# Ordering of weight cuts, down-projection staging and stores in the gate-and-up stage of the fused transformer layer

A Trainium2 kernel in raw Bass, reviewed for correctness before it was run.

## The reference

~~~python
import numpy as np
import jax
import jax.numpy as jnp
def _softmax(x, axis=-1):
    return jax.nn.softmax(x, axis=axis)
def _gelu(x):
    return jax.nn.gelu(x, approximate=True)
def _silu(x):
    return jax.nn.silu(x)
def _sigmoid(x):
    return jax.nn.sigmoid(x)
def _layernorm(x, axis=-1, eps=1e-05):
    m = jnp.mean(x, axis=axis, keepdims=True)
    v = jnp.var(x, axis=axis, keepdims=True)
    return (x - m) / jnp.sqrt(v + eps)
def _scatter_add(tgt, idx, src, axis=0):
    return tgt.at[idx].add(src)
def _segment_sum(src, seg, n):
    return jax.ops.segment_sum(src, seg, n)
kernel_name = 'mk_sandwich_d1_jaxref_r4_d31c33'
def setup_inputs(seed: int=0):
    np.random.seed(seed)
    _w = jnp.asarray
    def _L0_attn_setup():
        import jax, jax.numpy as jnp
        import numpy as np
        B, T, D = (1, 512, 1024)
        H, G = (32, 8)
        HD = D // H
        REP = H // G
        KV_DIM = 2 * HD * G
        key = jax.random.key(seed)
        k0, k1, k2, k3 = jax.random.split(key, 4)
        x = jax.random.normal(k0, (B, T, D), dtype=jnp.float32)
        Wq = jax.random.normal(k1, (D, D), dtype=jnp.float32) * 0.02
        Wkv = jax.random.normal(k2, (D, KV_DIM), dtype=jnp.float32) * 0.02
        Wo = jax.random.normal(k3, (D, D), dtype=jnp.float32) * 0.02
        bo = jnp.zeros((D,), dtype=jnp.float32)
        return {'x': x, 'Wq': Wq, 'Wkv': Wkv, 'Wo': Wo, 'bo': bo}
    _L0_attn_in = _L0_attn_setup()
    def _L0_ffn_setup():
        import jax, jax.numpy as jnp
        import numpy as np
        GROUP = 64
        def dequantize(W_q, scale, zero):
            out, half = W_q.shape
            hi = W_q >> 4 & 15
            lo = W_q & 15
            w = jnp.stack([hi, lo], axis=-1).reshape(out, half * 2).astype(scale.dtype)
            w = w.reshape(out, -1, GROUP)
            w = (w - zero[:, :, None]) * scale[:, :, None]
            return w.reshape(out, half * 2)
        key = jax.random.key(seed)
        ks = jax.random.split(key, 10)
        hidden, inter = (1024, 2752)
        B, S = (4, 256)
        x = jax.random.normal(ks[0], (B, S, hidden), dtype=jnp.float32)
        gate_Wq = jax.random.randint(ks[1], (inter, hidden // 2), 0, 64, dtype=jnp.int32)
        up_Wq = jax.random.randint(ks[2], (inter, hidden // 2), 0, 64, dtype=jnp.int32)
        down_Wq = jax.random.randint(ks[3], (hidden, inter // 2), 0, 64, dtype=jnp.int32)
        gate_scale = jax.random.uniform(ks[4], (inter, hidden // GROUP)) * 0.01 + 0.0001
        gate_zero = jax.random.uniform(ks[5], (inter, hidden // GROUP)) * 15.0
        up_scale = jax.random.uniform(ks[6], (inter, hidden // GROUP)) * 0.01 + 0.0001
        up_zero = jax.random.uniform(ks[7], (inter, hidden // GROUP)) * 15.0
        down_scale = jax.random.uniform(ks[8], (hidden, inter // GROUP)) * 0.01 + 0.0001
        down_zero = jax.random.uniform(ks[9], (hidden, inter // GROUP)) * 15.0
        return {'x': x, 'gate_Wq': gate_Wq, 'up_Wq': up_Wq, 'down_Wq': down_Wq, 'gate_scale': gate_scale, 'gate_zero': gate_zero, 'up_scale': up_scale, 'up_zero': up_zero, 'down_scale': down_scale, 'down_zero': down_zero}
    _L0_ffn_in = _L0_ffn_setup()
    _d = {'L0_attn_x': _L0_attn_in['x'], 'L0_attn_Wq': _L0_attn_in['Wq'], 'L0_attn_Wkv': _L0_attn_in['Wkv'], 'L0_attn_Wo': _L0_attn_in['Wo'], 'L0_attn_bo': _L0_attn_in['bo'], 'L0_ffn_gate_Wq': _L0_ffn_in['gate_Wq'], 'L0_ffn_up_Wq': _L0_ffn_in['up_Wq'], 'L0_ffn_down_Wq': _L0_ffn_in['down_Wq'], 'L0_ffn_gate_scale': _L0_ffn_in['gate_scale'], 'L0_ffn_gate_zero': _L0_ffn_in['gate_zero'], 'L0_ffn_up_scale': _L0_ffn_in['up_scale'], 'L0_ffn_up_zero': _L0_ffn_in['up_zero'], 'L0_ffn_down_scale': _L0_ffn_in['down_scale'], 'L0_ffn_down_zero': _L0_ffn_in['down_zero']}
    _x0 = _d['L0_attn_x']
    _d['L0_attn_x'] = jax.random.normal(jax.random.fold_in(jax.random.key(seed), 1), (1, 2048, 1024), dtype=_x0.dtype)
    del _x0
    return _d
def reference(L0_attn_x, L0_attn_Wq, L0_attn_Wkv, L0_attn_Wo, L0_attn_bo, L0_ffn_gate_Wq, L0_ffn_up_Wq, L0_ffn_down_Wq, L0_ffn_gate_scale, L0_ffn_gate_zero, L0_ffn_up_scale, L0_ffn_up_zero, L0_ffn_down_scale, L0_ffn_down_zero):
    def _L0_attn_ref(x, Wq, Wkv, Wo, bo):
        import jax, jax.numpy as jnp
        import numpy as np
        B, T, D = (1, 512, 1024)
        H, G = (32, 8)
        HD = D // H
        REP = H // G
        KV_DIM = 2 * HD * G
        b, t, d = x.shape
        q = jnp.dot(x, Wq).reshape(b, t, H, HD).transpose(0, 2, 1, 3)
        kv = jnp.dot(x, Wkv).reshape(b, t, G, 2, HD).transpose(2, 3, 0, 1, 4)
        k, v = (kv[:, 0], kv[:, 1])
        k = jnp.broadcast_to(k[:, :, None], (G, b, REP, t, HD)).reshape(b, H, t, HD)
        v = jnp.broadcast_to(v[:, :, None], (G, b, REP, t, HD)).reshape(b, H, t, HD)
        scores = jnp.einsum('bhqd,bhkd->bhqk', q, k)
        causal = jnp.triu(jnp.ones((t, t), dtype=bool), 1)
        scores = jnp.where(causal[None, None], -jnp.inf, scores)
        weights = jax.nn.softmax(scores * (1.0 / HD ** 0.5), axis=-1)
        ctx = jnp.einsum('bhqk,bhkd->bhqd', weights, v)
        ctx = ctx.transpose(0, 2, 1, 3).reshape(b, t, d)
        return jnp.dot(ctx, Wo) + bo
    def _L0_ffn_ref(x, gate_Wq, up_Wq, down_Wq, gate_scale, gate_zero, up_scale, up_zero, down_scale, down_zero):
        import jax, jax.numpy as jnp
        import numpy as np
        GROUP = 64
        def dequantize(W_q, scale, zero):
            out, half = W_q.shape
            hi = W_q >> 4 & 15
            lo = W_q & 15
            w = jnp.stack([hi, lo], axis=-1).reshape(out, half * 2).astype(scale.dtype)
            w = w.reshape(out, -1, GROUP)
            w = (w - zero[:, :, None]) * scale[:, :, None]
            return w.reshape(out, half * 2)
        Wg = dequantize(gate_Wq, gate_scale, gate_zero)
        Wu = dequantize(up_Wq, up_scale, up_zero)
        Wd = dequantize(down_Wq, down_scale, down_zero)
        g = jnp.einsum('bsh,ih->bsi', x, Wg)
        u = jnp.einsum('bsh,ih->bsi', x, Wu)
        h = jax.nn.silu(g) * u
        return jnp.einsum('bsi,hi->bsh', h, Wd)
    x = L0_attn_x
    x = x + _layernorm(_L0_attn_ref(_layernorm(x, axis=-1), L0_attn_Wq, L0_attn_Wkv, L0_attn_Wo, L0_attn_bo), axis=-1)
    x = x + _layernorm(_L0_ffn_ref(_layernorm(x, axis=-1), L0_ffn_gate_Wq, L0_ffn_up_Wq, L0_ffn_down_Wq, L0_ffn_gate_scale, L0_ffn_gate_zero, L0_ffn_up_scale, L0_ffn_up_zero, L0_ffn_down_scale, L0_ffn_down_zero), axis=-1)
    return x
_drawn_inputs = setup_inputs
def setup_inputs(seed=0):
    import zlib
    import numpy as np
    out = dict(_drawn_inputs(seed))
    spreads = {'L0_attn_bo': (0.0, 0.1)}
    factors = {}
    for name, (base, spread) in spreads.items():
        noise = np.random.default_rng([zlib.crc32(name.encode()), seed]).standard_normal(out[name].shape)
        drawn = base * np.exp(spread * noise) if base else spread * noise
        out[name] = jnp.asarray(drawn.astype(out[name].dtype))
    for name, factor in factors.items():
        out[name] = (out[name] * factor).astype(out[name].dtype)
    return out
~~~

## The kernel before

This version failed with a data race:

~~~text
RaceCondition: Single-core race (core 0)
READ(e_w_hi) without proper synchronization with prior op WRITE(e_w_hi) which is Activation instruction #1395, but this READ is only synchronized with Activation instructions through #1383.
Prior Instruction I-24688 : ACT Activation wait:S[e_scaled]>=13 out=[dt.float16@e_w_hi_set+1024:[[7168, 128], [1, 1024]]] in=[dt.float32@e_w_set+1024:[[2048, 128], [1, 1024]], 0, 256, 0] func=ActivationFunctionType.Copy  update:S[e_cut_hi]++1
Current Instruction I-18999 :  PE Matmult wait:S[e_silu_done]>=14 out=[dt.float32@e_ps_set+2560:[[4096, 128], [1, 512]]] in=[dt.float16@x2_hi_set+512:[[16384, 128], [1, 512]], dt.float16@e_w_hi_set+1024:[[7168, 128], [1, 128]]] start_tensor_calc=True stop_tensor_calc=False tile_size=(128, 128) tile_position=(0, 0) 
~~~

Parts that the change does not touch are left out, as marked.

~~~python
from contextlib import ExitStack
import concourse.bass as bass
from concourse import mybir
P = 128
BANK = 512
F32, F16, BF16, I32 = mybir.dt.float32, mybir.dt.float16, mybir.dt.bfloat16, mybir.dt.int32
ALU = mybir.AluOpType
ACT = mybir.ActivationFunctionType
AX = mybir.AxisListType
EPS = 1e-5
HEADS, GROUPS = 32, 8
QGROUP = 64
XS = 16.0
WS = 1024.0
QS = 16.0
CS = 64.0
HS = 16.0
MS = QS * QS
MASKED = -1.0e30
LEAST = -3.0e38
def build_constants(nc, ident, identb, causal, ones, sem):
    zeroed, made = sem("consts_zeroed"), sem("consts_made")
# ... lines 23 to 35 left out
class RowNorm:
    def __init__(self, nc, ctx, sem, name, in_scale, out_scale):
        self.nc = nc
        self.keep, self.root_scale = in_scale ** -2, (in_scale / out_scale) ** 2
        sb = lambda n, s: ctx.enter_context(nc.sbuf_tensor(f"{name}_{n}", s, F32))
# ... lines 41 to 70 left out
def project_qk(nc, x, wq, wkv, ident, x_hi, x_lo, w_hi, w_lo, wv_hi, wv_lo, qk_hi, qk_lo, sem):
    T, D = x.shape
    KC = D // P
    QK = qk_hi.shape[0]
    NB, TILES, COLS = T // BANK, BANK // P, QK // P
    VC = wv_hi.shape[2]
    RING = 5
    WBUF = 4
    assert COLS == 2 * RING
    TURN_AFTER = {2: 0, 4: 1, 7: 2, 8: 3}
    NORM_AFTER = {0: 0, 4: 1}
# ... lines 82 to 89 left out
    with ExitStack() as ctx:
        sb = lambda n, s, d=F32: ctx.enter_context(nc.sbuf_tensor("b_" + n, s, d))
        X, XN = sb("x", [P, TILES, D]), sb("xn", [P, TILES, D])
        W = sb("w", [P, WBUF, D + 2 * VC])
        HI, LO = sb("hi", [P, RING, BANK], F16), sb("lo", [P, RING, BANK], F16)
        norm = RowNorm(nc, ctx, sem, "b_norm", 1.0, XS)
        XT = ctx.enter_context(nc.psum_tensor("b_xt", [P, KC * P], F32))
        PS = ctx.enter_context(nc.psum_tensor("b_ps", [P, RING, BANK], F32))
# ... lines 98 to 244 left out
def attend(nc, x_hi, x_lo, wv_hi, wv_lo, qk_hi, qk_lo, v_sb, ident, identb, causal, ones, c_hi, c_lo, sem):
    T = qk_hi.shape[1]
    D = c_hi.shape[1] * P
    HD = D // HEADS
    NT, NB, REP = T // P, T // BANK, HEADS // GROUPS
    TPB = BANK // P
    STACK = 3 * HD
    RING = 5
    HALF = BANK // 2
    exp_scale = float(HD) ** -0.5 / MS
    VC = wv_hi.shape[2]
# ... lines 256 to 264 left out
    STEPS = len(steps)
# ... lines 266 to 275 left out
    VISITS = len(visits)
    assert sorted((t, u) for parts in visits for t, u, _, _ in parts) == [
        (t, u) for t in range(NT) for u in range(t // TPB + 1)]
    LEAD = 17
# ... lines 280 to 295 left out
    SUMS = len(sums)
# ... lines 297 to 317 left out
    EARLY = NT // 4
    with ExitStack() as ctx:
        sb = lambda n, s, d=F32: ctx.enter_context(nc.sbuf_tensor("c_" + n, s, d))
        ps = lambda n, s, d=F32: ctx.enter_context(nc.psum_tensor("c_" + n, s, d))
        Q, K = sb("q", [STACK + 1, 2, NB, REP, BANK], F16), sb("k", [STACK + 1, 2, T], F16)
        QH, KH = sb("qh", [P, 2, T], F16), sb("kh", [P, 2, T], F16)
        PROB = sb("prob", [P, RING * REP, BANK])
        MAXES, NEGMAX = sb("maxes", [P, 2, NB, REP, TPB, NB]), sb("negmax", [P, TPB * REP])
        MROW = sb("mrow", [TPB * REP, P], F16)
        C, R, CN = sb("c", [P, 2, BANK]), sb("r", [P, BANK]), sb("cn", [P, BANK])
        ST, RT = sb("st", [P, BANK]), sb("rt", [P, BANK // HD])
        S1 = ps("s1", [P, REP, BANK])
        S2 = ps("s2", [P, 2, BANK])
        CTX, SUM = ps("ctx", [P, BANK]), ps("sum", [P, BANK])
# ... lines 332 to 381 left out
        def _(pe):
# ... lines 383 to 460 left out
            def half_value_tile(i, half):
                if half == 0 and i >= 2:
                    pe.wait_ge(v_done, i - 1)
                KC = x_hi.shape[1]
# ... lines 465 to 549 left out
        def _(dve):
            def visit(g, v):
                for half in range(2):
                    heads = slice(2 * half, 2 * half + 2)
                    dve.wait_ge(unit_done, 2 * (VISITS * g + v) + half + 1)
                    for t, u, w, at in visits[v]:
                        last = nc.vector.tensor_reduce(MAXES[:, g % 2, t // TPB, heads, t % TPB, u],
                                                       S1[:, heads, at:at + w], AX.X, ALU.max)
                    last.then_inc(maxed, 1)
            def join_maxima(g, b):
# ... lines 560 to 563 left out
                nc.vector.tensor_reduce(NEGMAX[:, :], MAXES[:, g % 2, b, :, :, 0:b + 1]
                                        .rearrange("p h t u -> p (h t) u"),
                                        AX.X, ALU.max, negate=True).then_inc(max_done, 1)
            def write_maxima(g, b):
                n = NB * g + b
                if n:
                    dve.wait_ge(max_stored, 16 * n)
                dve.wait_ge(turn_done, n + 1)
                nc.vector.tensor_scalar(MROW[:, :], S1[0:TPB * REP, 0, 0:P], 1.0 / MS, None, ALU.mult
                                        ).then_inc(row_written, 1)
            def ahead_of(g, v):
# ... lines 575 to 598 left out
            for g in range(GROUPS):
                for s in range(STEPS):
                    for b in range(NB):
                        i = s - last_of[b] - 3
                        if 0 <= i < 2:
                            invert_piece(g, b, i)
                        elif g and 0 <= i + STEPS < 2:
                            invert_piece(g - 1, b, i + STEPS)
                    if s in turn_in and g + turn_in[s][0] < GROUPS:
                        write_maxima(g + turn_in[s][0], turn_in[s][1])
                    ahead, v = visit_in.get(s, (GROUPS, 0))
                    if g + ahead < GROUPS:
                        visit(g + ahead, v)
# ... lines 612 to 617 left out
        def _(pool):
# ... lines 619 to 647 left out
            for g in range(GROUPS):
                for a, c in pairs:
                    b = steps[a][0]
                    if a == first_of[b]:
                        for earlier, of in cut_at.get(b, []):
                            if g + earlier >= 0:
                                cut_context(g + earlier, of)
                    add_pair(g, a, c)
            cut_context(GROUPS - 1, NB - 2)
            cut_context(GROUPS - 1, NB - 1)
def project_context(nc, c_hi, c_lo, wo, bo, x, x1_dram, ident, x2_hi, x2_lo, sem):
    KC, T = c_hi.shape[1], c_hi.shape[2]
    D = KC * P
    PAIRS = T // P // 2
# ... lines 662 to 666 left out
    with ExitStack() as ctx:
        sb = lambda n, s, d=F32: ctx.enter_context(nc.sbuf_tensor("d_" + n, s, d))
        WO, BO = sb("wo", [P, 2, D]), sb("bo", [P, D])
# ... lines 670 to 673 left out
        YP = ctx.enter_context(nc.psum_tensor("d_yp", [P, 2, D], F32))
        XT = ctx.enter_context(nc.psum_tensor("d_xt", [P, 2, D], F32))
# ... lines 676 to 700 left out
        def _(pe):
            def product_chunk(i, s, k):
                ch, cl = (c[:, k, tokens(i, s)] for c in (c_hi, c_lo))
                for stat, w, a, z in ((ch, wo_hi, 1, 0), (ch, wo_lo, 0, 0), (cl, wo_hi, 0, 1)):
                    for n in range(0, D, BANK):
                        last = nc.tensor.matmul(YP[:, s, n:n + BANK], stat, w[:, k, n:n + BANK],
                                                start=(k == 0 and a == 1), stop=(k == KC - 1 and z == 1))
                return last
            def product(i, s):
# ... lines 710 to 735 left out
        def _(dve):
# ... lines 737 to 745 left out
            def body(i, first=False, last=False):
                read_product(i, 1)
                y_norm.on_vector(dve, i, lambda s: dve.wait_ge(y_read, 2 * i + s + 1),
                                 lambda s: Y[:, s, :], lambda s: Y[:, s, :], y_normed)
                if not first:
                    cut_turned(i - 1)
                if not last:
                    dve.wait_ge(x1_done, 2 * i + 1)
                    read_product(i + 1, 0)
# ... lines 755 to 786 left out
        def _(pool):
            def residual(i, first):
                for s in range(2):
                    if not first:
                        pool.wait_ge(x1_stored[s], 16 * i)
                    pool.wait_ge(x_loaded[s], 16 * i + 16)
# ... lines 793 to 797 left out
def gate_and_up(nc, x2_hi, x2_lo, quantised, wd_hi, wd_lo, h_hi, h_lo, sem):
    KC, T = x2_hi.shape[1], x2_hi.shape[2]
    D = KC * P
    NB = T // BANK
    inter = quantised[0][0].shape[1]
    FULL, REST = inter // P, inter % P
    RUN = QGROUP // 2
    JC = D // 2 // P
    assert FULL % 4 == 1 and REST == QGROUP and NB == 4 and D == 2 * BANK and JC == 4
    GATE, UP, DOWN = range(3)
    GS = WS / 4
    in_scale = 1.0 / (XS * GS)
    PLAIN = 5
    pairs = [("gate", 0), ("up", 0), ("rest", FULL), ("gate", 2), ("up", 2)]
    pairs += [(kind, c) for c in range(4, FULL - 1, 2) for kind in ("gate", "up")] + [("both", FULL - 1)]
    PAIRS = len(pairs)
# ... lines 814 to 816 left out
    def tasks_of(q):
        role_, c = pairs[q]
        if role_ == "both":
            return [(GATE, c), (UP, c)]
        return [(None, c)] if role_ == "rest" else [(("gate", "up").index(role_), c + i) for i in range(2)]
    downs = [(m, half) for m in range(FULL // 2 + 2) for half in range(2)]
    tasks = [(0, i) + task for i, task in enumerate(tasks_of(0))]
    AT_START = len(tasks)
    beside, task_no, down_in = {}, {(0, i): i for i in range(AT_START)}, {}
    def put(u, task):
        beside.setdefault(u, []).append(len(tasks))
        tasks.append(task)
    for u in units:
        q, p = u
        if q + 1 < PAIRS and p < len(tasks_of(q + 1)):
            task_no[q + 1, p] = len(tasks)
            put(u, (q + 1, p) + tasks_of(q + 1)[p])
        places = [1] if p == 0 and q + 1 < PAIRS and q != PLAIN else [0, 1] if q + 1 == PAIRS else []
        for place in places:
            number = sum(1 for t in tasks if t[2] == DOWN)
            if number < len(downs):
                down_in.setdefault(u, []).append(number)
                put(u, (None, place, DOWN, number))
    assert sum(1 for t in tasks if t[2] == DOWN) == len(downs)
    unit_of = {k: u for u, ks in beside.items() for k in ks}
    down_task = [k for k, t in enumerate(tasks) if t[2] == DOWN]
    def fast(q):
        return q >= PLAIN
# ... lines 845 to 856 left out
    def joins(q):
        return ["U2", "U3", "22", "U4", "11", "21", "12"] if fast(q) else []
    def weight_cuts(q):
        return ["W1"] if role(q) == "rest" else ["W1", "S", "W2"] if fast(q) else ["W1", "W2"]
    def numbered(names):
        return {key: n + 1 for n, key in enumerate((q, p, name) for q, p in units for name in names(q))}
    product_no, silu_no, h_no, join_no = (numbered(f) for f in (products, silus, hs, joins))
    copy_no = {u: n + 1 for n, u in enumerate(u for u in units if fast(u[0]))}
    cut_no = {key: n + 1 for n, key in enumerate((q, name) for q in range(PAIRS) for name in weight_cuts(q))}
    def sums_before(q):
        return 4 * (q - PLAIN)
    bank_of = {key: (n - 1) % 8 for key, n in product_no.items()}
    def last_reader(u, name):
        q, _ = u
        if not fast(q):
            return ("silu", silu_no[u + (name,)]) if role(q) == "gate" else ("h", h_no[u + (name,)])
        if name == "P1":
# ... lines 874 to 882 left out
    for u in units:
        q, p = u
        for name in silus(q):
            silu_waits[u + (name,)] = slot_user.get((p, silu_slot(name)))
        for name in hs(q):
            slot_user[p, silu_slot(silu_of(q, name)[1])] = h_no[u + (name,)]
# ... lines 889 to 892 left out
    def rows_of_words(task):
        _, _, kind, at = task
        if kind != DOWN or downs[at][0] < FULL // 2:
            return P, 2
        return (P, 1) if downs[at][0] == FULL // 2 else (REST, 1)
# ... lines 898 to 909 left out
    def copies(task):
        _, _, kind, at = task
        return 3 * len(down_loads(at)) if kind == DOWN else 3 if kind is not None else 2 * (1 + 2 * P // RUN)
    def loaded_by(k):
        return 16 * sum(copies(tasks[i]) for i in range(k % 2, k + 1, 2))
    made_beside = {(0, 0): [(0, 0)], (0, 1): [(0, 1)], (1, 0): [(0, 2)], (1, 1): [(0, 3)], (2, 0): [], (2, 1): [],
                   (3, 0): [(1, 0), (1, 1)], (3, 1): [(1, 2), (1, 3)]}
    T_MADE = 3 * 2 * JC
    raw_loaded = [sem(f"e_raw_loaded{s}") for s in range(2)]
    unpacked, shifted, scaled, summed = (sem(f"e_{n}") for n in ("unpacked", "shifted", "scaled", "summed"))
    cut_hi, cut_lo = sem("e_cut_hi"), sem("e_cut_lo")
    down_hi, down_lo, down_hi_stored, down_lo_stored = (
        sem(f"e_down_{n}") for n in ("hi", "lo", "hi_stored", "lo_stored"))
    product, copied, joined, silu_done = (sem(f"e_{n}") for n in ("product", "copied", "joined", "silu_done"))
# ... lines 924 to 928 left out
    with ExitStack() as ctx:
        sb = lambda n, s, d=F32: ctx.enter_context(nc.sbuf_tensor("e_" + n, s, d))
        RAW, NIBBLES = sb("raw", [P, 2, BANK], I32), sb("nibbles", [P, 2, BANK], I32)
        ZEROS, SCALES = sb("zeros", [P, 2, BANK]), sb("scales", [P, 2, BANK])
        W, S = sb("w", [P, 2, 2, BANK]), sb("s", [P, 3, BANK])
        w_hi, w_lo = (sb(n, [P, 2, 7, BANK], F16) for n in ("w_hi", "w_lo"))
        t_hi, t_lo = (sb(n, [P, 2, 3, JC, BANK], F16) for n in ("t_hi", "t_lo"))
        SUMS = sb("sums", [P, 3, BANK])
        DH, DL = sb("dh", [P, 2, BANK], F16), sb("dl", [P, 2, BANK], F16)
        SILU, H = sb("silu", [P, 2, 4, BANK]), sb("h", [P, 2, BANK])
        HH, HL = sb("hh", [P, 2, BANK], F16), sb("hl", [P, 2, BANK], F16)
        PS = ctx.enter_context(nc.psum_tensor("e_ps", [P, 8, BANK], F32))
# ... lines 941 to 972 left out
        def tile_of(u, name):
            if not fast(u[0]):
                return bank(u, name), product, product_no[u + (name,)]
            return summed_in(u, name), joined, join_no[u + (name,)]
        @block.sync
        def _(sp):
            def load(k):
                slot = k % 2
                if k >= 2:
                    sp.wait_ge(scaled, k - 1)
                _, _, kind, at = tasks[k]
                if kind == DOWN:
                    words, scales, zeros = quantised[DOWN]
                    half = downs[at][1]
                    cols = slice(half * BANK, (half + 1) * BANK)
                    for first, n, row in down_loads(at):
                        g = row // RUN
                        sp.dma_start(RAW[first:first + n, slot, :], words[row:row + n, cols]
                                     ).then_inc(raw_loaded[slot], 16)
                        for table, dst in ((zeros, ZEROS), (scales, SCALES)):
                            sp.dma_start(dst[first:first + n, slot, :],
                                         table[g:g + n // RUN, cols].unsqueeze(1).broadcast_to([n // RUN, RUN, BANK])
                                         ).then_inc(raw_loaded[slot], 16)
                elif kind is not None:
                    words, scales, zeros = quantised[kind]
                    sp.dma_start(RAW[:, slot, :].rearrange("p (j i) -> p j i", j=JC),
# ... lines 999 to 1003 left out
                else:
                    for of in (GATE, UP):
# ... lines 1006 to 1010 left out
                        for r in range(P // RUN):
                            for table, dst in ((zeros, ZEROS), (scales, SCALES)):
                                sp.dma_start(dst[r * RUN:(r + 1) * RUN, slot, :]
                                             .rearrange("p (j i) -> p j i", j=JC)[:, :, into],
                                             table[r:r + 1, at * BANK:].rearrange("r (j i) -> r j i", j=JC)
                                             .broadcast_to([RUN, JC, REST])).then_inc(raw_loaded[slot], 16)
            def store_down(number):
                m, half = downs[number]
                n, planes = rows_of_words(tasks[down_task[number]])
                c = 2 * m if planes == 2 else FULL - 1 + m - FULL // 2
                cols = slice(half * BANK, (half + 1) * BANK)
                for buf, done, dram, stored in ((DH, down_hi, wd_hi, down_hi_stored), (DL, down_lo, wd_lo, down_lo_stored)):
                    sp.wait_ge(done, number + 1)
                    sp.dma_start(dram[c * P:c * P + n * planes, cols].rearrange("(c p) d -> p c d", c=planes),
                                 buf[0:n, 0:planes, :]).then_inc(stored, 16)
            for k in range(AT_START + 2):
                load(k)
            for u in units:
                for k in beside.get(u, []):
                    if k + 2 < len(tasks):
                        load(k + 2)
                q, p = u
                for name in hs(q):
                    i = h_no[u + (name,)] - 1
                    c, half = output(q, name)
                    n = height(q)
                    at = slice((2 * p + half) * BANK, (2 * p + half + 1) * BANK)
                    sp.wait_ge(hi_done, i + 1)
                    sp.dma_start(h_hi[c * P:c * P + n, at], HH[0:n, i % 2, :]).then_inc(hi_stored[i % 2], 16)
                    sp.wait_ge(lo_done, i + 1)
                    sp.dma_start(h_lo[c * P:c * P + n, at], HL[0:n, i % 2, :]).then_inc(lo_stored[i % 2], 16)
                for number in down_in.get(u, []):
                    store_down(number)
            sp.wait_ge(down_hi_stored, 16 * len(downs))
            sp.wait_ge(down_lo_stored, 16 * len(downs))
            for s in range(2):
                sp.wait_ge(hi_stored[s], 16 * (len(h_no) // 2))
                sp.wait_ge(lo_stored[s], 16 * (len(h_no) // 2))
        @block.tensor
        def _(pe):
            readers = {}
            def bank_free(u, name):
                at = bank_of[u + (name,)]
                if at in readers:
                    signal, value = readers[at]
                    pe.wait_ge(counter[signal], value)
                readers[at] = last_reader(u, name)
            def quarter(u, name, slot, rows, first, last):
                out, (xh, xl), s = bank(u, name), rows, u[0] % 2
                for j in range(JC):
                    wh, wl = (w[:, s, slot, j * P:(j + 1) * P] for w in (w_hi, w_lo))
                    nc.tensor.matmul(out, wh, xh[:, j, :], start=(first and j == 0), stop=False)
                    nc.tensor.matmul(out, wh, xl[:, j, :], start=False, stop=False)
                    done = nc.tensor.matmul(out, wl, xh[:, j, :], start=False, stop=(last and j == JC - 1))
                return done
            def plain(u):
                q, p = u
                for name in products(q):
                    bank_free(u, name)
                    row, col = (0, int(name) - 1) if len(name) == 1 else (int(name[0]) - 1, int(name[1]) - 1)
                    if row and col == 0:
                        pe.wait_ge(cut_lo, cut_no[q, "W2"])
                    quarter(u, name, (A11, S3)[row], b_of(p, 0, col), True, False)
                    quarter(u, name, (A12, A22)[row], b_of(p, 1, col), False, True).then_inc(product, 1)
            def strassen(u):
                q, p = u
                steps = (("P1", None, A11, b_of(p, 0, 0)), ("P6", "S", S2, t_of(p, 2)), ("P7", "W2", S3, t_of(p, 3)),
                         ("P5", None, S1, t_of(p, 1)), ("P2", None, A12, b_of(p, 1, 0)), ("P4", None, A22, t_of(p, 4)),
                         ("P3", None, S4, b_of(p, 1, 1)))
                for name, weights, slot, rows in steps:
                    bank_free(u, name)
                    if weights:
                        pe.wait_ge(cut_lo, cut_no[q, weights])
                    if q == PLAIN and name == "P6":
                        pe.wait_ge(t_cut_lo, t_no(p, 3, JC - 1))
                    if q == PLAIN and name == "P4":
                        pe.wait_ge(t_cut_lo, t_no(p, 4, JC - 1))
                    quarter(u, name, slot, rows, True, True).then_inc(product, 1)
            for u in units:
                pe.wait_ge(cut_lo, cut_no[u[0], "W1"])
                (strassen if fast(u[0]) else plain)(u)
        @block.vector
        def _(dve):
            def unpack(k):
                slot, (q, i, kind, at) = k % 2, tasks[k]
                n, planes = rows_of_words(tasks[k])
                if k:
                    dve.wait_ge(shifted, k)
                dve.wait_ge(raw_loaded[slot], loaded_by(k))
                for part, plane, odd in unpacks(tasks[k]):
                    if odd:
                        last = nc.vector.tensor_scalar(NIBBLES[part, plane, :], RAW[part, slot, :], 15, None,
                                                       ALU.bitwise_and)
                    else:
                        last = nc.vector.tensor_scalar(NIBBLES[part, plane, :], RAW[part, slot, :], 4, 15,
                                                       ALU.logical_shift_right, ALU.bitwise_and)
                last.then_inc(unpacked, 1)
                if k >= AT_START:
                    dve.wait_ge(cut_lo, cut_no[unit_of[k][0], weight_cuts(unit_of[k][0])[-1]])
                earlier = sum(1 for t in tasks[:k] if t[2] == DOWN)
                if earlier:
                    dve.wait_ge(down_lo, earlier if i == 1 or q is not None else max(earlier - 1, 1))
                dve.wait_ge(unpacked, k + 1)
                nc.vector.tensor_tensor(W[0:n, i, 0:planes, :], NIBBLES[0:n, 0:planes, :],
                                        ZEROS[0:n, slot, :].unsqueeze(1).broadcast_to([n, planes, BANK]),
                                        ALU.subtract).then_inc(shifted, 1)
            def cut_down(number):
                n, planes = rows_of_words(tasks[down_task[number]])
                i = tasks[down_task[number]][1]
                dve.wait_ge(down_hi, number + 1)
                if number:
                    dve.wait_ge(down_lo_stored, 16 * number)
                nc.vector.scalar_tensor_tensor(DL[0:n, 0:planes, :], W[0:n, i, 0:planes, :], WS, DH[0:n, 0:planes, :],
                                               ALU.mult, ALU.subtract).then_inc(down_lo, 1)
            def cut(q, name):
                dve.wait_ge(cut_hi, cut_no[q, name])
                (lo, of), (hi, _) = cut_of(name, q, w_lo), cut_of(name, q, w_hi)
                nc.vector.scalar_tensor_tensor(lo, of, GS, hi, ALU.mult, ALU.subtract).then_inc(cut_lo, 1)
            def make_t1_t2(p, j):
                (b11, l11), (b12, l12), (b22, l22) = ((hi[:, j, :], lo[:, j, :]) for hi, lo in (
# ... lines 1131 to 1160 left out
            def gated(u, name):
                q, p = u
                if name not in hs(q):
                    return
                n, i = height(q), h_no[u + (name,)] - 1
# ... lines 1166 to 1174 left out
            def join(u, name):
                q, p = u
                no = join_no[u + (name,)]
                of, with_, out = {"U2": ("P6", P1, U2), "U3": ("P7", U2, U3), "22": ("P5", U3, None),
                                  "U4": ("P5", U2, U2), "11": ("P2", P1, None), "21": ("P4", U3, None),
                                  "12": ("P3", U2, None)}[name]
                if name == "U2":
                    dve.wait_ge(copied, copy_no[u])
                if no > 1:
                    dve.wait_ge(joined, no - 1)
                key = u + (name,)
                if name in ("U2", "U3") and u == (PLAIN, 0):
                    dve.wait_ge(t_cut_lo, t_no(0, 4, JC - 1))
                if out is None:
                    out = summed_in(u, name)
                    if key in silu_waits and silu_waits[key]:
                        dve.wait_ge(h_done, silu_waits[key])
                    if key in h_no and h_no[key] > 2:
                        dve.wait_ge(lo_done, h_no[key] - 2)
                dve.wait_ge(product, product_no[u + (of,)])
                nc.vector.tensor_tensor(out, bank(u, of), with_, ALU.add).then_inc(joined, 1)
            def plain(u):
                q, p = u
                names = products(q)
                if u in made_beside:
                    for n, (of, j) in enumerate(made_beside[u]):
                        make_t1_t2(of, j)
                        cut_t(of, 1, j)
                        cut_t(of, 2, j)
                        gated(u, names[n])
                        cut_t(of, 3, j)
                    cut(q + 1, weight_cuts(q + 1)[p]) if p < len(weight_cuts(q + 1)) else None
                    for number in down_in.get(u, []):
                        cut_down(number)
                    for name in names[len(made_beside[u]):]:
                        gated(u, name)
                else:
                    gated(u, names[0])
                    cut(q + 1, weight_cuts(q + 1)[p])
                    for j in (2 * p, 2 * p + 1):
                        make_t4(0, j)
                    gated(u, names[1])
                    for number in down_in.get(u, []):
                        cut_down(number)
                    gated(u, names[2])
                    for j in (2 * p, 2 * p + 1):
                        cut_t(0, 4, j)
                    for name in weight_cuts(q + 1)[2:] if p else []:
                        cut(q + 1, name)
                    gated(u, names[3])
            def strassen(u):
                q, p = u
                cuts = weight_cuts(q + 1) if q + 1 < PAIRS else []
                late = u == (PLAIN, 0)
                join(u, "U2")
# ... lines 1230 to 1242 left out
                for name in cuts[p:p + 1]:
                    cut(q + 1, name)
                for number in down_in.get(u, []):
                    cut_down(number)
                join(u, "11")
# ... lines 1248 to 1254 left out
                for name in cuts[2:] if p else []:
                    cut(q + 1, name)
                join(u, "12")
                gated(u, "12")
                if role(q) == "both":
                    gated(u, "22")
            for k in range(AT_START):
                unpack(k)
            for name in weight_cuts(0):
                cut(0, name)
            for u in units:
                for k in beside.get(u, []):
                    unpack(k)
                (strassen if fast(u[0]) else plain)(u)
        @block.scalar
        def _(act):
            def cut(q, name):
                hi, of = cut_of(name, q, w_hi)
                if name == "S":
                    act.wait_ge(summed, sums_before(q) + 3)
                elif name == "W2" and fast(q):
                    act.wait_ge(summed, sums_before(q) + 4)
                else:
                    act.wait_ge(scaled, task_no[q, ("W1", "W2").index(name)] + 1)
                nc.scalar.activation(hi, of, ACT.Copy, scale=GS).then_inc(cut_hi, 1)
            def cut_down(number):
                k = down_task[number]
                n, planes = rows_of_words(tasks[k])
                act.wait_ge(scaled, k + 1)
                if number:
                    act.wait_ge(down_hi_stored, 16 * number)
                    act.wait_ge(down_lo, number)
                nc.scalar.activation(DH[0:n, 0:planes, :], W[0:n, tasks[k][1], 0:planes, :], ACT.Copy, scale=WS
                                     ).then_inc(down_hi, 1)
            def cut_t(p, i, j):
# ... lines 1290 to 1297 left out
            def silu(u, name):
                q, p = u
                if name not in silus(q):
                    return
                of, signal, value = tile_of(u, name)
# ... lines 1303 to 1308 left out
            def lead(u, name):
                q, _ = u
                if name not in hs(q):
                    return
                n, i = height(q), h_no[u + (name,)] - 1
                if i >= 2:
                    act.wait_ge(hi_stored[i % 2], 16 * (i // 2))
                    act.wait_ge(lo_done, i - 1)
                act.wait_ge(h_done, i + 1)
                nc.scalar.activation(HH[0:n, i % 2, :], H[0:n, i % 2, :], ACT.Copy).then_inc(hi_done, 1)
            def plain(u):
                q, p = u
                names = products(q)
                if u in made_beside:
                    for n, (of, j) in enumerate(made_beside[u]):
                        cut_t(of, 1, j)
                        cut_t(of, 2, j)
                        silu(u, names[n])
                        lead(u, names[n])
                        cut_t(of, 3, j)
                    cut(q + 1, weight_cuts(q + 1)[p]) if p < len(weight_cuts(q + 1)) else None
                    for number in down_in.get(u, []):
                        cut_down(number)
                    for name in names[len(made_beside[u]):]:
                        silu(u, name)
                        lead(u, name)
                else:
                    lead(u, names[0])
                    cut(q + 1, weight_cuts(q + 1)[p])
                    lead(u, names[1])
                    for number in down_in.get(u, []):
                        cut_down(number)
                    for j in (2 * p, 2 * p + 1):
                        cut_t(0, 4, j)
                    lead(u, names[2])
                    for name in weight_cuts(q + 1)[2:] if p else []:
                        cut(q + 1, name)
                    lead(u, names[3])
            def strassen(u):
                q, p = u
                cuts = weight_cuts(q + 1) if q + 1 < PAIRS else []
                late = u == (PLAIN, 0)
                act.wait_ge(t_cut_lo, t_no(0, 4, JC - 1))
# ... lines 1352 to 1359 left out
                for name in cuts[p:p + 1]:
                    cut(q + 1, name)
                for number in down_in.get(u, []):
                    cut_down(number)
                if role(q) != "both":
                    silu(u, "22")
                    lead(u, "22")
                for name in cuts[2:] if p else []:
                    cut(q + 1, name)
                silu(u, "11")
                lead(u, "11")
# ... lines 1371 to 1378 left out
                if role(q) == "both":
                    lead(u, "22")
            for name in weight_cuts(0):
                cut(0, name)
            for u in units:
                (strassen if fast(u[0]) else plain)(u)
        @block.gpsimd
        def _(pool):
            def scale(k):
                n, planes = rows_of_words(tasks[k])
                w = W[0:n, tasks[k][1], 0:planes, :]
                pool.wait_ge(shifted, k + 1)
                nc.gpsimd.tensor_tensor(w, w, SCALES[0:n, k % 2, :].unsqueeze(1).broadcast_to([n, planes, BANK]), ALU.mult
# ... lines 1392 to 1428 left out
            for u in units:
                q, p = u
                for k in beside.get(u, []):
                    scale(k)
                if p and q + 1 < PAIRS and fast(q + 1):
                    sums(q + 1)
                for of, j in made_beside.get(u, []):
                    make_t3(of, j)
                for name in hs(q):
                    trail(u, name)
def project_down(nc, h_hi, h_lo, w_hi, w_lo, x1_dram, out, sem):
    D = w_hi.shape[1]
    inter, T = h_hi.shape
    FULL, REST = inter // P, inter % P
    CHUNKS = FULL + 1
    BLOCK = 2 * P
    ROUNDS = T // BLOCK // 2
    APART = 16
# ... lines 1447 to 1452 left out
    with ExitStack() as ctx:
        sb = lambda n, s, d=F32: ctx.enter_context(nc.sbuf_tensor("f_" + n, s, d))
        wd_hi, wd_lo = (sb(n, [P, CHUNKS, D], F16) for n in ("wd_hi", "wd_lo"))
        H_HI, H_LO = (sb(n, [P, 2, CHUNKS, BLOCK], F16) for n in ("h_hi", "h_lo"))
        X = sb("x", [P, 2, 2, D])
        Z = sb("z", [P, 2, 2, D])
        norm = RowNorm(nc, ctx, sem, "f_norm", HS * WS, 1.0)
        YP = ctx.enter_context(nc.psum_tensor("f_yp", [P, 2, 2, D], F32))
# ... lines 1461 to 1495 left out
        def _(pe):
            def part_product(u, s, c):
                hh, hl = (h[:, u, c, s * P:(s + 1) * P] for h in (H_HI, H_LO))
                for stat, w, a, z in ((hh, wd_hi, 1, 0), (hh, wd_lo, 0, 0), (hl, wd_hi, 0, 1)):
                    for n in range(0, D, BANK):
                        last = nc.tensor.matmul(YP[:, u, s, n:n + BANK], stat, w[:, c, n:n + BANK],
                                                start=(c == 0 and a == 1), stop=(c == CHUNKS - 1 and z == 1))
                return last
            def arrived(c):
# ... lines 1505 to 1531 left out
        def _(dve):
            def normalise(i, u, first):
                if not first:
                    dve.wait_ge(stored[u], 16 * i)
                norm.on_vector(dve, 2 * i + u, lambda s: dve.wait_ge(product, 4 * i + 2 * u + s + 1),
# ... lines 1537 to 1567 left out
def sandwich_layer(nc, x, wq, wkv, wo, bo, gate_q, up_q, down_q, gate_s, gate_z, up_s, up_z,
                   down_s, down_z, out):
    T, D = x.shape
    NT, KC = T // P, D // P
    VC = wkv.shape[1] // 2
    QK = D + VC
    inter = gate_q.shape[1]
    qk_hi, qk_lo = (nc.dram_tensor(n, (QK, T), F16).ap() for n in ("qk_hi", "qk_lo"))
    h_hi, h_lo = (nc.dram_tensor(n, (inter, T), F16).ap() for n in ("h_hi", "h_lo"))
    wd_hi, wd_lo = (nc.dram_tensor(n, (inter, D), F16).ap() for n in ("wd_hi", "wd_lo"))
    x1_dram = nc.dram_tensor("x1_dram", (T, D), F32).ap()
    with ExitStack() as whole:
        def sem(name):
            return whole.enter_context(nc.semaphore(name))
        def tensor(stack, name, shape, dtype, side="left"):
            return stack.enter_context(nc.sbuf_tensor(name, shape, dtype, side=side))
# ... lines 1584 to 1602 left out
INPUTS = ["L0_attn_x", "L0_attn_Wq", "L0_attn_Wkv", "L0_attn_Wo", "L0_attn_bo", "L0_ffn_gate_Wq", "L0_ffn_up_Wq",
# ... lines 1604 to 1611 left out
def kernel(**inputs):
# ... lines 1613 to 1618 left out
    for name in INPUTS:
# ... lines 1620 to 1624 left out
        if name.startswith(("L0_ffn_gate", "L0_ffn_up")):
            a = a[:, even_then_odd(a.shape[1])]
            if not name.endswith("Wq"):
                a = np.concatenate(by_run(a), axis=1)
        a = np.ascontiguousarray(a)
        arrays[name] = a
        args.append(nc.dram_tensor(name, a.shape, mybir.dt.from_np(a.dtype), kind="ExternalInput").ap())
    args.append(nc.dram_tensor("out", shape[1:], F32, kind="ExternalOutput").ap())
# ... lines 1633 to 1636 left out
~~~

## The change

The gate-and-up stage multiplies with plain blocks for the first five weight pairs and Strassen-Winograd products afterwards. Beside these products it dequantises the down-projection weights and stores them to DRAM as fp16 high and low parts. This version makes every second-row plain product wait for its weights and makes a dequantised tile wait only for the last down task that used the same half of `W`. It also stores the down weights before the unit's `h` tiles, so that the last unit pair can carry two down tasks per unit.

~~~diff
--- before.py
+++ after.py
@@ -1028,8 +1028,10 @@
             for u in units:
                 for k in beside.get(u, []):
                     if k + 2 < len(tasks):
                         load(k + 2)
+                for number in down_in.get(u, []):
+                    store_down(number)
                 q, p = u
                 for name in hs(q):
                     i = h_no[u + (name,)] - 1
                     c, half = output(q, name)
@@ -1038,10 +1040,8 @@
                     sp.wait_ge(hi_done, i + 1)
                     sp.dma_start(h_hi[c * P:c * P + n, at], HH[0:n, i % 2, :]).then_inc(hi_stored[i % 2], 16)
                     sp.wait_ge(lo_done, i + 1)
                     sp.dma_start(h_lo[c * P:c * P + n, at], HL[0:n, i % 2, :]).then_inc(lo_stored[i % 2], 16)
-                for number in down_in.get(u, []):
-                    store_down(number)
             sp.wait_ge(down_hi_stored, 16 * len(downs))
             sp.wait_ge(down_lo_stored, 16 * len(downs))
             for s in range(2):
                 sp.wait_ge(hi_stored[s], 16 * (len(h_no) // 2))
@@ -1067,9 +1067,9 @@
                 q, p = u
                 for name in products(q):
                     bank_free(u, name)
                     row, col = (0, int(name) - 1) if len(name) == 1 else (int(name[0]) - 1, int(name[1]) - 1)
-                    if row and col == 0:
+                    if row:
                         pe.wait_ge(cut_lo, cut_no[q, "W2"])
                     quarter(u, name, (A11, S3)[row], b_of(p, 0, col), True, False)
                     quarter(u, name, (A12, A22)[row], b_of(p, 1, col), False, True).then_inc(product, 1)
             def strassen(u):
@@ -1106,11 +1106,11 @@
                                                        ALU.logical_shift_right, ALU.bitwise_and)
                 last.then_inc(unpacked, 1)
                 if k >= AT_START:
                     dve.wait_ge(cut_lo, cut_no[unit_of[k][0], weight_cuts(unit_of[k][0])[-1]])
-                earlier = sum(1 for t in tasks[:k] if t[2] == DOWN)
+                earlier = [t[3] for t in tasks[:k] if t[2] == DOWN and t[1] == i]
                 if earlier:
-                    dve.wait_ge(down_lo, earlier if i == 1 or q is not None else max(earlier - 1, 1))
+                    dve.wait_ge(down_lo, earlier[-1] + 1)
                 dve.wait_ge(unpacked, k + 1)
                 nc.vector.tensor_tensor(W[0:n, i, 0:planes, :], NIBBLES[0:n, 0:planes, :],
                                         ZEROS[0:n, slot, :].unsqueeze(1).broadcast_to([n, planes, BANK]),
                                         ALU.subtract).then_inc(shifted, 1)
@@ -1202,9 +1202,10 @@
                         cut_t(of, 1, j)
                         cut_t(of, 2, j)
                         gated(u, names[n])
                         cut_t(of, 3, j)
-                    cut(q + 1, weight_cuts(q + 1)[p]) if p < len(weight_cuts(q + 1)) else None
+                    for name in weight_cuts(q + 1)[p:p + 1]:
+                        cut(q + 1, name)
                     for number in down_in.get(u, []):
                         cut_down(number)
                     for name in names[len(made_beside[u]):]:
                         gated(u, name)
@@ -1325,9 +1326,10 @@
                         cut_t(of, 2, j)
                         silu(u, names[n])
                         lead(u, names[n])
                         cut_t(of, 3, j)
-                    cut(q + 1, weight_cuts(q + 1)[p]) if p < len(weight_cuts(q + 1)) else None
+                    for name in weight_cuts(q + 1)[p:p + 1]:
+                        cut(q + 1, name)
                     for number in down_in.get(u, []):
                         cut_down(number)
                     for name in names[len(made_beside[u]):]:
                         silu(u, name)
~~~

## The check

The check is the build for the chip, then a run in the instruction-level simulator with its race detector on. The run must end, and the outputs must be finite and agree with the reference within bounds. The ways it can end:

A. it passes
B. a data race: two accesses to the same memory (SBUF, PSUM or DRAM) that nothing orders, a PSUM bank conflict among them
C. a semaphore race: a wait that different increments can meet, or an increment or clear that is not ordered with a wait and can change what the wait sees
D. deadlock or hang: instructions wait on each other for ever, whether the build finds the cycle, the simulator stops, or the run times out
E. NaN or inf turns up in an output or on the way
F. wrong values: finite, but they differ from the reference by more than the check allows
G. a read of memory that was never written or still holds another tile's data, or an access out of bounds
H. the build refuses the kernel: no space, an operand or instruction that the hardware rules do not allow, or a check of the builder such as low-precision accumulation
I. the chip stops the program with an error

## The review, before the run

**The reported race (`w_hi` slots 2 and 3).** ACT writes `w_hi`, DVE writes `w_lo` after `dve.wait_ge(cut_hi, ...)`, and PE reads both.
- Task numbering gives 0 and 1 at start, then 2, 3 in unit (0,0) and so on, so task 12 is the second half of pair 4. That matches `e_scaled>=13`.
- Product 30 falls in bank 5, so the reader is the second product of unit (4,0). It reads token column 1 with second-row weights.
- The old `if row and col == 0` waited only at "21", which comes later in that pair. `if row:` covers every second-row product.
- "rest" has only `W1`, and its one-character names give row 0, so no missing key is looked up.
- `cut_no[4, "W2"]` is produced in unit (3,1), which does not depend on PE's unit (4,0). There is no cycle.

**`W[:, i]` reuse.** Readers of the scaled tiles are the weight cuts, the Pool sums and `cut_down`.
- Weight reads are closed by the wait on the last cut of `unit_of[k][0]`. For fast pairs that cut follows `summed >= sums_before(q) + 4`.
- Down reads are closed by `dve.wait_ge(down_lo, earlier[-1] + 1)`. `down_lo` comes after `down_hi`, so both readers have finished.
- Downs use `i == 1` except in pair 21, so dropping the wait for half-0 weight tasks exposes nothing.
- `NIBBLES` is still guarded by `shifted`, and the raw slots by `scaled`.

**Last pair.** There are 24 downs: 20 from pairs 0 to 20 without pair 5, then two in each of (21,0) and (21,1).
- Number 21 at half 1 now waits for `down_lo >= 20`, met in unit (20,0).
- The old count asked for 21 before DVE could reach `cut_down(20)`, which could never be met.
- Numbers 22 and 23 wait for 21 and 22, both produced in (21,0).

**SP order.** `store_down` now stands before the unit's `h` stores, so no engine may need one of those stores before its `cut_down`.
- (1,0): only h index 0 precedes it, and it waits for no store.
- (2,0): no `h` tile precedes it.
- (4,0): indices 12 and 13 precede it. They need stores through 10 and 11, from unit (2,1). Index 14, which needs store 12, comes after `cut_down` on both ACT and DVE.
- Strassen units: the visible ACT leads come after `cut_down`.
- Pair 21: ACT's second `cut_down` needs store 20. SP reaches it after loads that wait only for this unit's own scales. The "22" gating of role "both" comes at the end, so DVE does not wait on a later ACT step.

**Stores and counts.** `DH` and `DL` are rewritten only after `down_hi_stored` and `down_lo_stored` reach 16 × number. The `h` tiles number 88, so each parity stores 44, matching the final waits. Rows for m = 11 end at 2752, within the tensor.

**Weight-set reuse.** `cut(q+1)` overwrites the set of pair q-1 without a product wait. ACT has already waited in order on that pair's last silu or `h_done`, which closes it.

**The slice loops.** `weight_cuts(q + 1)[p:p + 1]` issues the same cuts as the conditional expression did.

**Numerics.** No scale, shape, dtype or formula changes. Accumulation flags are also unchanged: each product starts its own bank once and accumulates there. The Trainium skill's PSUM page says a starting matmul clears the written-bits of its bank, which is safe with one group per bank.

**Least trust.** The earlier run stopped at the first product that raced in pair 4. The hand-over to Strassen at (5,0), with its late T4 making, its shared `SUMS` scratch and the omitted joins, may never have been checked in this arrangement. The visible `t_cut_lo` waits look sufficient, but the scratch for the second half's T4 is not shown. The two-down units of pair 21 are next, and they close on paper.

Chances: A 60%, B 16%, C 2%, D 9%, E 2%, F 7%, G 2%, H 1%, I 1%.

Forecast: A

## The result

The version passed the check. It also gave the right result on a Trainium2 chip.

## Why

**Second-row weights in the plain products.** The earlier run decides this place. Its message has ACT writing `e_w_hi` at offset 1024 for 1024 elements behind `e_scaled>=13`, and PE reading slot 2 with tokens from offset 512.

Counting `tasks` explains the 13. There are two at the start, then (0,0) adds 2 and 3, (0,1) adds 4, (1,0) adds 5 and 6, (2,0) adds 7 and 8, (2,1) adds 9, (3,0) adds 10 and 11, and (3,1) adds 12. Task 12 is half 1 of pair 4, which feeds `W2`.

The cut numbers are 1 and 2, 3 and 4, 5, 6 and 7, then 8 and 9 for pair 4. PE waited for 8 at the start of the unit but needed 9. The old test `if row and col == 0` skipped the product with row 1 and column 1.

With `if row:`, every second-row product executes `pe.wait_ge(cut_lo, cut_no[q, "W2"])`. That also covers `w_hi`, because DVE's cut first waits on `cut_hi`. Cut 9 is made in unit (3,1), so the new wait closes no cycle.

**Reuse of a half of `W`.** The line `dve.wait_ge(down_lo, earlier[-1] + 1)` names the last down task on the same half. `down_lo` follows `down_hi`, so both readers are done by then.

The 24 downs are numbered 0 to 19 in pairs 0 to 20 without pair 5, then 20 and 21 in (21,0), and 22 and 23 in (21,1). Number 20 is the first down on half 0, and the `cut_lo` wait covers the weights that were there. Number 21 waits for 20, which `cut_down(19)` in (20,0) supplies. Numbers 22 and 23 wait for 21 and 22, both supplied in (21,0).

Two slips in this line, of which the first would matter:
- Without `t[1] == i`, number 21 would wait for 21. On DVE both `unpack` calls stand before `strassen`, which holds `cut_down(20)`. DVE would wait for its own later instruction. The old formula gives the same 21 (no run reached it).
- Without the `+ 1`, the wait would no longer cover that last down cut itself, and its ordering would rest on DVE's queue order and the other waits there (not run).

**Store order on SP.** In (21,0) ACT runs `cut_down(20)`, then `cut_down(21)`, and at its end `lead(u, "22")`. `cut_down(21)` waits for `down_hi_stored` of 336, which is the store of number 20.

In the old SP order the `h` stores stood before that store and needed the late lead's `hi_done`. ACT would have waited for SP and SP for ACT (no run reached it). With `store_down` first, the store itself waits for `down_hi` and `down_lo`, the loads ahead of it wait only for this unit's scales, and the chain advances one down at a time.

The move could have hurt a unit with three `h` tiles ahead of `cut_down`, since the third needs the first one's store. Unit (1,0) has one such tile. Unit (4,0) has two, with indices 12 and 13, which need 10 and 11 from (2,1).

**Slice loops.** `weight_cuts(q + 1)[p:p + 1]` gives the same cuts as the conditional, and none for half 1 of "rest".

**What is not settled.** All the edits were run together. The pass with the earlier race shows that the race is gone. It does not show that the two hangs would have occurred without the other edits. The handover at (5,0) rests partly on lines not printed, so for it the evidence is the pass itself.

## On a chip

A simulator pass leaves open the real completion timing of the DMAs; the Trainium skill's page "DMA: Bandwidth & Descriptors" says that only the full count on a semaphore means all data has landed. The printed code waits for full totals before reuse, as in `act.wait_ge(down_hi_stored, 16 * number)`, and the chip result was right. How repeated chip runs would behave is not shown.

## The review in hindsight

The forecast was right. Two steps decided it. The first identified the racing read as the second product of unit (4,0), with "`if row:` covers every second-row product" as its cure. The second walked the last pair with numbers: "Number 21 at half 1 now waits for `down_lo >= 20`, met in unit (20,0)".

The check of what stands ahead of `cut_down` in (1,0), (2,0) and (4,0) was also the right test for the moved stores, because a third `h` tile there would have hung.

One real gap is small. The review shows that the new store order is safe but does not say what the old one would have done. With `store_down(20)` after the unit's `h` stores, ACT's `cut_down(21)` and the late `lead(u, "22")` would have formed a cycle with SP. That makes the move a necessary edit in the last pair.

The caution about the handover at (5,0) was fair, given that the earlier run stopped in pair 4; the pass answered it.

## What to carry to other kernels

When a wait is placed on one product of a group, check that this product is issued first; an earlier product that reads the same data runs without the wait, as the race in pair 4 showed. When a buffer has two halves, check that the waits for a reuse cover the last readers of the same half on every engine, and work out the last loop trip, where the pattern of tasks changes. When stores are moved in one queue, list for each engine what stands before the step that the store waits for, and check that none of it needs a store that now comes later.
